# A change to a kernel

A Trainium2 kernel in raw Bass for eight cores. Each change is traced through the code before it is run; then its result is given, and at the end why.

## The inputs

From the reference program:

~~~python
kernel_name = 'mk_recurrent_d1_jaxref_1024_0486b5'
def setup_inputs(seed: int = 0):
    np.random.seed(seed)
    _w = jnp.asarray
    def _L0_attn_setup():
        import jax, jax.numpy as jnp
        import numpy as np
        NUM_HEADS = 16
        USE_MASKING = True
        NEG_INF = -1000000000.0
        key = jax.random.key(seed)
        k1, k2 = jax.random.split(key)
        B, S, D = (2, 2048, 1024)
        x = jax.random.normal(k1, (B, S, D), dtype=jnp.float32)
        qkv_weights = jax.random.normal(k2, (D, 3 * D), dtype=jnp.float32) * (1.0 / np.sqrt(D))
        return {'x': x, 'qkv_weights': qkv_weights}
    _L0_attn_in = _L0_attn_setup()
    def _L0_ffn_setup():
        import jax, jax.numpy as jnp
        import numpy as np
        B, S, IN, OUT = (4, 8192, 1024, 1024)
        EPS = 1e-06
        def _xla_quantized_matmul(x2d, weight_q, weight_scale):
            amax = jnp.max(jnp.abs(x2d), axis=-1, keepdims=True)
            x_scale = jnp.maximum(amax, EPS) / 127.0
            x_q = jnp.clip(jnp.round(x2d / x_scale), -128, 127).astype(jnp.int8)
            acc = jax.lax.dot_general(x_q, weight_q, (((1,), (1,)), ((), ())), preferred_element_type=jnp.int32)
            return acc.astype(jnp.float32) * x_scale * weight_scale[None, :]
        key = jax.random.key(seed)
        k1, k2, k3, k4 = jax.random.split(key, 4)
        x = jax.random.normal(k1, (B, S, IN), dtype=jnp.float32)
        weight_q = jax.random.randint(k2, (OUT, IN), -128, 128, dtype=jnp.int32).astype(jnp.int8)
        weight_scale = jax.random.uniform(k3, (OUT,), dtype=jnp.float32, minval=0.001, maxval=0.01)
        bias = jax.random.normal(k4, (OUT,), dtype=jnp.float32) * 0.01
        return {'x': x, 'weight_q': weight_q, 'weight_scale': weight_scale, 'bias': bias}
    _L0_ffn_in = _L0_ffn_setup()
    _d = {
        "L0_attn_x": _L0_attn_in["x"],
        "L0_attn_qkv_weights": _L0_attn_in["qkv_weights"],
        "L0_ffn_weight_q": _L0_ffn_in["weight_q"],
        "L0_ffn_weight_scale": _L0_ffn_in["weight_scale"],
        "L0_ffn_bias": _L0_ffn_in["bias"],
    }
    _x0 = _d["L0_attn_x"]
    _d["L0_attn_x"] = jax.random.normal(jax.random.fold_in(jax.random.key(seed), 1), (4, 4096, 1024), dtype=_x0.dtype)
    del _x0
    return _d
~~~

## The kernel

This version passes the check below. Parts that the changes do not touch are left out, as marked.

~~~python
import numpy as np
import ml_dtypes
import concourse.bass as bass
import concourse.mybir as mybir
from contextlib import ExitStack
from concourse.bass_utils import run_bass_kernel_spmd
F32 = mybir.dt.float32
BF16 = mybir.dt.bfloat16
I8 = mybir.dt.int8
AF = mybir.ActivationFunctionType
ALU = mybir.AluOpType
AX = mybir.AxisListType
# ... lines 13 to 36 stand in the diff
        self.place = {}
# ... lines 38 to 54 stand in the diff
        return (n - 4) % self.NT
    def residuals(self):
        seq, self.added = [], []
        for e in self.seq:
            seq.append(e)
            if e == self.begun:
                seq.extend((("res", 0), ("res", 1)))
            if e[0] in ("gt", "out"):
                self.added.append(e)
                seq.append(("res", len(self.added) + 1))
        self.seq = [e for e in seq if e[0] != "res" or e[1] < len(self.added)]
# ... lines 66 to 73 stand in the diff
                add(("tr", i + 1))
            add(("kk", i))
            if i + 3 < NT:
                add(("norm", i + 3))
            if i + NX < NT:
                add(("load", i + NX))
            if i >= 1:
                add(("scat", i - 1))
            if i + 4 < NT:
                add(("stats", i + 4))
            for at, kind in ((6, "wv"), (11, "wq"), (16, "w8"), (20, "cst")):
                if i == at:
                    add((kind,))
        add(("scat", NT - 1))
    def fillers(self):
        NT, NC, NU = self.NT, self.NC, len(self.units)
        at = {x: n for n, x in enumerate(self.units)}
# ... lines 91 to 116 stand in the diff
        later = []
        gated = set()
        outs = []
        now = {"u": -1, "ffn": -1}
        def later_upto(upto):
            for item in sorted(it for it in later if it[0] <= upto):
                if item not in later:
                    continue
                later.remove(item)
                kind, n = item[1]
                if kind == "th":
                    seq.append(("th", n))
                    later.append((now["u"] + 2, ("gate", n)))
                elif kind == "pq":
                    seq.append(item[1])
                    later.append((now["u"] + 2, ("xtq", n)))
                elif kind == "xtq":
                    pass
                elif kind != "gate":
                    seq.append(item[1])
                elif n >= 4:
                    seq.append(("gt", n))
                else:
                    seq.append(("gm", n))
                    gated.add(n)
                    flush()
        def all_later(kinds):
            while any(it[1][0] in kinds for it in later):
                later_upto(min(it[0] for it in later if it[1][0] in kinds))
        def flush():
            while outs and len(gated) == 4:
                seq.append(("out", outs.pop(0)))
        def prepare(n):
            if n + 1 < NT:
                later.append((now["u"] + 1, ("pl", n + 1)))
            if n < NT:
                for ahead, kind in ((1, "pn"), (3, "pm"), (5, "pq")):
                    later.append((now["u"] + ahead, (kind, n)))
        def begin(g):
            groups.remove(g)
            e = g["e"]
            if e[0] == "xt":
# ... lines 159 to 174 stand in the diff
            return 2.0 if e[0] == "xt" else 1.0
        def pace(u):
            most = 0.0
            w = sum(weight(e) for e in open_group)
            r, v = 0.0, u
            for g in groups:
                while v < g["by"] and v < NU:
                    r += room[v]
                    v += 1
                w += g["w"]
                most = max(most, w / max(r, 0.5))
            return most
        def may(g, u):
            if g["e"][0] in ("xt", "f"):
                first = next(h for h in groups if h["e"][0] in ("xt", "f"))
                if first is not g or g["e"][0] == "xt" and any(
                        it[1][0] == "pq" or it[1][0] == "xtq" for it in later):
                    return False
            return g["after"] < u
        def demand(e):
            while e not in have:
                if open_group:
                    step()
# ... lines 198 to 229 stand in the diff
                    if g is None:
                        credit = min(credit, 2.0)
                        break
                    if g["e"][0] == "f" and seq[-1] == ("xt", g["e"][1]):
                        credit = min(credit, 4.0)
                        break
                    begin(g)
                if credit < weight(open_group[0]):
                    break
                credit -= weight(open_group[0])
                step()
        while groups or open_group:
            if not open_group:
                begin(groups[0])
            step()
        all_later(("th", "gate"))
        while pend:
            av(pend.pop(0))
def build_program(S=4096):
    NT = S // 128
    NC = S // TC
# ... lines 251 to 258 stand in the diff
    wq_h = nc.dram_tensor("wq", [D, DL], F32, kind="ExternalInput").ap()
    wk_h = nc.dram_tensor("wk", [D, DL], F32, kind="ExternalInput").ap()
    wv_h = nc.dram_tensor("wv", [D, DL], F32, kind="ExternalInput").ap()
    w8_h = nc.dram_tensor("w8", [D, DL], I8, kind="ExternalInput").ap()
    wsc_h = nc.dram_tensor("wsc", [DL], F32, kind="ExternalInput").ap()
    bia_h = nc.dram_tensor("bia", [DL], F32, kind="ExternalInput").ap()
    idb_h = nc.dram_tensor("idb", [128, 128], BF16, kind="ExternalInput").ap()
    out_h = nc.dram_tensor("out", [S, DL], F32, kind="ExternalOutput").ap()
    stack = ExitStack()
    def sb(name, shape, dt, st=stack):
        return st.enter_context(nc.sbuf_tensor(name, shape, dt))
    def ps(name, shape, dt):
# ... lines 271 to 277 stand in the diff
    Wq = sb("Wq", [128, 8, DL], BF16)
    w8s = sb("w8s", [128, 8, DL], BF16)
    idb = sb("idb_s", [128, 128], BF16)
    nhalf = sb("nhalf", [128, 1], F32)
    mv = sb("mv", [128, NT, 2], F32)
    bnst = sb("bnst", [128, 2, 12], F32)
# ... lines 284 to 299 stand in the diff
    wkst = [w[:].rearrange("p k f -> p (k f)").bitcast(F32).rearrange("p (k f) -> p k f", f=DL)
            for w in (Wq, w8s)]
    eT = [sb(f"eT{i}", [128, 1024], BF16) for i in range(NE)]
    x2 = [sb(f"x2_{i}", [128, D], F32) for i in range(2)]
# ... lines 304 to 319 stand in the diff
    s_cst, s_id, s_st = sem("const_in"), sem("ident_in"), sem("out_at")
# ... lines 321 to 326 stand in the diff
    s_xn = [sem("act_xn"), sem("pool_xnb")]
    s_tr, s_xT, s_k, s_sca = sem("pe_tr"), sem("act_xnT"), sem("pe_k"), sem("dve_scatter")
    s_pn, s_pmx, s_pq1, s_pq = sem("pool_xn"), sem("dve_max"), sem("dve_quant1"), sem("dve_quant")
# ... lines 330 to 346 stand in the diff
    def sync_program(s):
        for e in plan.seq:
            if e[0] == "wk":
                for j in range(4):
                    s.dma_start(out=staged(j), in_=wk_h[256 * j:256 * j + 256, :].rearrange(
                        "(kk p) f -> p kk f", p=128)).then_inc(s_wk[j], 16)
            elif e[0] == "load":
                i = e[1]
# ... lines 355 to 357 left out
            elif e[0] == "pl":
                n, i = e[1], plan.token(e[1])
                if n < 2:
                    s.wait_ge(s_k, NT)
                else:
                    s.wait_ge(s_pq, n - 1)
                s.dma_start(out=x2[n % 2][:], in_=x_h[128 * i:128 * i + 128, :]).then_inc(s_x2[n % 2], 16)
            elif e[0] == "res":
                m = e[1]
                src, n = plan.added[m]
                if m >= 2:
                    s.wait_ge(s_res, m - 1)
                if src == "gt":
                    i = plan.token(n)
# ... lines 372 to 384 stand in the diff
    def pool_program(g):
        g.memset(nhalf[:], -0.5).then_inc(s_half, 1)
        for e in plan.seq:
            if e[0] == "wv":
                g.dma_start(**weights(Wv, wv_h)).then_inc(s_wv, 16)
            elif e[0] == "cast":
                for j in (1, 3):
                    g.wait_ge(s_wk[j], 16)
                    g.tensor_copy(Wk[:, 2 * j:2 * j + 2, :], staged(j)).then_inc(s_wkc[1], 1)
            elif e[0] == "wq":
                for h in (0, 1):
                    g.wait_ge(s_wkc[h], 2)
                g.dma_start(**weights(Wq, wq_h)).then_inc(s_wq, 16)
            elif e[0] == "w8":
                g.dma_start(**weights(w8s, w8_h)).then_inc(s_w8, 16)
            elif e[0] == "stats":
# ... lines 401 to 403 left out
                g.tensor_scalar_add(vpe[:, b:b + 1], mv[:, i, 1:2], EPS_LN).then_inc(s_vpe, 1)
# ... lines 405 to 409 left out
                g.tensor_scalar(nmr[:, i:i + 1], mv[:, i, 0:1], rstd[:, i:i + 1], -1.0,
                                ALU.mult, ALU.mult).then_inc(s_nmr, 1)
            elif e[0] == "norm" and e[1] % 2 == 1:
                i = e[1]
                if i >= 3:
                    g.wait_ge(s_tr, i - 2)
                g.wait_ge(s_nmr, i + 1)
                g.tensor_scalar(xnb[i % 3][:], xst[i % NX][:], rstd[:, i:i + 1], nmr[:, i:i + 1],
                                ALU.mult, ALU.add).then_inc(s_xn[1], 1)
            elif e[0] == "pn":
                n, i = e[1], plan.token(e[1])
# ... lines 421 to 433 stand in the diff
            elif e[0] in ("gt", "out"):
                m = plan.added.index(e)
                if e[0] == "gt":
# ... lines 437 to 444 stand in the diff
                g.tensor_tensor(a, a, r, ALU.add).then_inc(s_res, 1)
    def vector_program(v):
        v.memset(v_aug[:, :, :, 64:65], 2.0).then_inc(s_ones, 1)
        for e in plan.seq:
            if e[0] == "stats":
                i = e[1]
                b = i % 2
                v.wait_ge(s_x[i % NX], 16 * (i // NX + 1))
                for h in (0, 1):
                    v.bn_stats(bnst[:, b, 6 * h:6 * h + 6],
                               xst[i % NX][:, 512 * h:512 * h + 512]).then_inc(s_bn, 1)
                v.wait_ge(s_bn, 2 * i + 2)
# ... lines 457 to 466 stand in the diff
                v.wait_ge(s_pn, n + 1)
                v.reduce_max(amx[:, col], x2[n % 2][:], AX.X, apply_absolute_value=True).then_inc(s_pmx, 1)
                v.wait_ge(s_pmx, 4 * n + 1)
                v.tensor_scalar_max(amx[:, col], amx[:, col], EPS_Q).then_inc(s_pmx, 1)
                v.wait_ge(s_pmx, 4 * n + 2)
                v.tensor_scalar_mul(xsc[:, col], amx[:, col], INV127)
                v.reciprocal(qinv[:, col], amx[:, col]).then_inc(s_pmx, 1)
                v.wait_ge(s_pmx, 4 * n + 3)
                v.tensor_scalar_mul(qinv[:, col], qinv[:, col], 127.0).then_inc(s_pmx, 1)
            elif e[0] == "pq":
                n = e[1]
                v.wait_ge(s_pmx, 4 * n + 4)
                v.tensor_scalar(x2[n % 2][:], x2[n % 2][:], qinv[:, n:n + 1], MAGIC,
                                ALU.mult, ALU.add).then_inc(s_pq1, 1)
                v.wait_ge(s_pq1, n + 1)
                if n >= 1:
                    v.wait_ge(s_bank, plan.bank("xt", n - 1) + 1)
                v.tensor_scalar_sub(xqb[:], x2[n % 2][:], MAGIC).then_inc(s_pq, 1)
# ... lines 485 to 509 stand in the diff
                c, j = i // 4, i % 4
# ... lines 511 to 517 stand in the diff
                v.wait_ge(s_th, n + 1)
                v.scalar_tensor_tensor(gB[:, n, :], th[:], 1.0, z1[:],
# ... lines 520 to 539 stand in the diff
        a.dma_start(out=idb[:], in_=idb_h).then_inc(s_id, 16)
        for e in plan.seq:
            if e[0] == "cast":
                for j in (0, 2):
                    a.wait_ge(s_wk[j], 16)
                    a.activation(Wk[:, 2 * j:2 * j + 2, :], staged(j), AF.Copy).then_inc(s_wkc[0], 1)
            elif e[0] == "cst":
                a.dma_start(out=wscB[:], in_=wsc_h.partition_broadcast(128)).then_inc(s_cst, 16)
                a.dma_start(out=biaB[:], in_=bia_h.partition_broadcast(128)).then_inc(s_cst, 16)
            elif e[0] == "norm" and e[1] % 2 == 0:
                i = e[1]
                if i >= 3:
                    a.wait_ge(s_tr, i - 2)
                a.wait_ge(s_nmr, i + 1)
                a.activation(xnb[i % 3][:], xst[i % NX][:], AF.Identity, bias=nmr[:, i:i + 1],
                             scale=rstd[:, i:i + 1]).then_inc(s_xn[0], 1)
            elif e[0] == "tr":
                i = e[1]
# ... lines 558 to 564 stand in the diff
                a.wait_ge(s_z, i + 1)
# ... lines 566 to 587 stand in the diff
                    t.wait_ge(s_xT, i - 1)
                t.wait_ge(s_xn[i % 2], i // 2 + 1)
                for k in range(8):
                    ins = t.transpose(pv[:, 128 * k:128 * k + 128],
                                      xnb[i % 3][:, 128 * k:128 * k + 128], idb[:])
                ins.then_inc(s_tr, 1)
            elif e[0] == "kk":
# ... lines 595 to 598 left out
                        t.wait_ge(s_wkc[h], 2)
                if i >= 4:
                    t.wait_ge(s_sca, i - 3)
                t.wait_ge(s_xT, i + 1)
                for m in (0, 1):
                    for k in range(8):
                        for h in (0, 1):
# ... lines 606 to 674 stand in the diff
                    t.wait_ge(s_exp, u + 1)
# ... lines 676 to 693 stand in the diff
    with nc.Block() as block:
        @block.sync
        def _(s):
            sync_program(s)
        @block.gpsimd
        def _(g):
            pool_program(g)
# ... lines 701 to 712 left out
def _get_nc(S):
    if S not in _NC_CACHE:
        _NC_CACHE[S] = build_program(S)
    return _NC_CACHE[S]
def kernel(L0_attn_x, L0_attn_qkv_weights, L0_ffn_weight_q, L0_ffn_weight_scale,
           L0_ffn_bias):
    x = np.asarray(L0_attn_x)
    W = np.asarray(L0_attn_qkv_weights)
    w8 = np.asarray(L0_ffn_weight_q)
    wsc = np.asarray(L0_ffn_weight_scale)
    bia = np.asarray(L0_ffn_bias)
    B, S, D_ = x.shape
    assert D_ == D
    ident_b = np.eye(128, dtype=ml_dtypes.bfloat16)
    nc = _get_nc(S)
    in_maps = []
    for c in range(8):
        b, half = c // 2, c % 2
        hs = DL * half
        in_maps.append({
# ... lines 733 to 739 stand in the diff
            "bia": np.ascontiguousarray(bia[hs:hs + DL]),
            "idb": ident_b,
        })
    res = run_bass_kernel_spmd(nc, in_maps, core_ids=list(range(8)))
    out = np.empty((B, S, D), dtype=np.float32)
    for c in range(8):
        b, half = c // 2, c % 2
        out[b][:, DL * half:DL * half + DL] = np.asarray(res.results[c]["out"])
    return out
~~~

## The check

Each version is built for the chip and then run in the instruction-level simulator with its race detector on. The run must end, and the outputs must be finite and agree with the reference within bounds. A version can fail by a data race, a semaphore race, a deadlock, NaN or inf, wrong values, a read of memory that it has not written, or a refusal by the build. The simulator fills memory that was never written with NaN and refuses most reads of bytes that still belong to an earlier tile. The race detector takes semaphore waits and drains, with what follows from them, as order. Queue order serves between TensorE's matmuls and transposes, except in the row-tile case below; on another engine it does not order a compute instruction's write after an earlier compute instruction's read, whatever the distance. It also counts as data races, when nothing orders them, two engines on one PSUM bank and 32-partition quadrant, reads included; two matmuls from different row tiles of one tiling mode into one bank and quadrant; and two Pool instructions in which different Q7 cores both read or both write the same 16 partitions, the cores being counted from each operand's start partition. A wait on an engine's compute instruction covers its earlier compute instructions. Most reads of SBUF or PSUM bytes last written under another tensor's name are refused, padding included.

## Change 1, to the kernel above

~~~diff
--- before.py
+++ after.py
@@ -13,24 +13,26 @@
 D = 1024
 DL = 512
 NPAIR = 4
+NH = 8
 TC = 512
 EPS_LN = 1e-5
 EPS_Q = 1e-6
 INV127 = 1.0 / 127.0
 MAGIC = 12582912.0
-NE = 9
+NE = 6
+NQ = 5
 NX = 6
 FFN = (0, 0, 1, 3, 5, 7, 8, 8)
-LAG, HOLD = 3, 4
+LAG, HOLD = 3, 1
 class Plan:
     def __init__(self, NT, NC):
         self.NT, self.NC = NT, NC
         self.seq = []
-        self.units = [(c, P, jb) for c in range(NC) for P in range(NPAIR) for jb in range(4 * c + 4)]
-        self.group = {(c, P): n for n, (c, P) in enumerate((c, P) for c in range(NC) for P in range(NPAIR))}
+        self.units = [(c, h, w) for c in range(NC) for h in range(NH) for w in range(2 * c + 2)]
+        self.group = {(c, h): n for n, (c, h) in enumerate((c, h) for c in range(NC) for h in range(NH))}
         self.ends = {}
-        for u, (c, P, jb) in enumerate(self.units):
-            self.ends[c, P] = u
+        for u, (c, h, w) in enumerate(self.units):
+            self.ends[c, h] = u
         self.first_part()
         self.second_part()
         self.residuals()
@@ -38,17 +40,27 @@
         count = {}
         for e in self.seq:
             kind = e[0]
-            if kind in ("q", "f", "v") and e[-1] < 7:
+            if kind in ("q", "f", "v") and e[-2:] != (1, 7):
                 continue
-            key = e[:-1] if kind in ("q", "f", "v") else e
+            key = e[:-2] if kind in ("q", "f", "v") else e
             for name in (kind,) + (("bank",) if kind in ("q", "f", "v", "xt") else ()) + (
-                    ("gate",) if kind in ("gt", "gm", "out") else ()):
+                    ("gate",) if kind in ("gt", "gm", "out") else ()) + (
+                    ("nth",) if kind in ("q", "f", "v") else ()):
                 self.place[name, key] = count.get(name, 0)
                 count[name] = count.get(name, 0) + 1
     def at(self, *key):
         return self.place[key[0], key]
     def bank(self, *key):
         return self.place["bank", key]
+    def pieces(self, u):
+        c, h, w = self.units[u]
+        if w < 2 * c:
+            return ((2 * w, 0, 0), (2 * w + 1, 0, 512))
+        if w == 2 * c:
+            return ((4 * c, 0, 0), (4 * c + 3, 384, 128))
+        return ((4 * c + 1, 128, 0), (4 * c + 2, 256, 256))
+    def nth(self, *key):
+        return self.place["nth", key]
     def gate(self, *key):
         return self.place["gate", key]
     def token(self, n):
@@ -66,8 +78,8 @@
     def first_part(self):
         NT, add = self.NT, self.seq.append
         for e in (("load", 0), ("load", 1), ("wk",), ("load", 2), ("load", 3), ("load", 4), ("load", 5),
-                  ("stats", 0), ("stats", 1), ("cast",), ("norm", 0), ("norm", 1), ("stats", 2),
-                  ("stats", 3), ("norm", 2), ("tr", 0)):
+                  ("stats", 0), ("norm", 0), ("cast",), ("stats", 1), ("norm", 1), ("tr", 0), ("stats", 2),
+                  ("stats", 3), ("norm", 2)):
             add(e)
         for i in range(NT):
             if i + 1 < NT:
@@ -91,26 +103,24 @@
         groups = []
         for c in range(NC):
             for f in range(NPAIR):
-                by = at[c, f, 0] - 2
-                if f:
-                    by = min(by, at[c, 0, 4 * c + 3])
-                groups.append({"e": ("q", c, f), "w": 8.0, "by": by, "after": self.ends[c - 1, f] if c else -1})
+                by = min(at[c, 2 * f, 0] - 5, at[c, 0, 2 * c + 1] if f else NU)
+                before = NPAIR * c + f - NQ
+                after = self.ends[before // NPAIR, 2 * (before % NPAIR) + 1] if before >= 0 else -1
+                groups.append({"e": ("q", c, f), "w": 16.0, "by": by, "after": after})
             for j in range(4):
-                groups.append({"e": ("v", 4 * c + j), "w": 8.0, "by": at[c, 0, 4 * c + j], "after": -1})
-        dues = [at[c, 0, 0] + 4 * (4 * c + 4) * (j + 1) // FFN[c] - 4 for c in range(NC) for j in range(FFN[c])]
+                by = at[c, 0, 2 * c + (j in (1, 2))]
+                groups.append({"e": ("v", 4 * c + j), "w": 16.0, "by": by, "after": -1})
+        dues = [at[c, 0, 0] + NH * (2 * c + 2) * (j + 1) // FFN[c] - 4 for c in range(NC) for j in range(FFN[c])]
         for n, by in enumerate(dues):
-            after = self.ends[self.token(n) // 4, NPAIR - 1] + LAG if n >= 4 else -1
+            after = self.ends[self.token(n) // 4, NH - 1] + LAG if n >= 4 else -1
             groups.append({"e": ("xt", n), "w": 2.0, "by": by - 6, "after": -1})
-            groups.append({"e": ("f", n), "w": 8.0, "by": by, "after": after})
+            groups.append({"e": ("f", n), "w": 16.0, "by": by, "after": after})
         groups.sort(key=lambda g: g["by"])
         return groups
     def second_part(self):
         NT, NC, units, seq = self.NT, self.NC, self.units, self.seq
         NU = len(units)
-        room = []
-        for c, P, jb in units:
-            jj = jb - 4 * c
-            room.append((1.0, 0.5, 0.0, 0.0)[jj] if jj > 0 else 1.0)
+        room = [1.0 if w < 2 * c else 0.6 for c, h, w in units]
         groups = self.fillers()
         have = set()
         open_group = []
@@ -159,16 +169,16 @@
                 all_later(("pl", "pn", "pm", "pq"))
                 open_group.append(e)
             else:
-                open_group.extend(e + (k,) for k in range(8))
+                open_group.extend(e + (half, k) for half in (0, 1) for k in range(8))
         def step():
             e = open_group.pop(0)
-            if e[0] == "f" and e[2] == 7:
+            if e[0] == "f" and e[2:] == (0, 7):
                 all_later(("th", "gate"))
             seq.append(e)
             if e[0] == "xt":
                 prepare(e[1] + 1)
-            elif e[-1] == 7:
-                have.add(e[:-1])
+            elif e[-2:] == (1, 7):
+                have.add(e[:-2])
                 if e[0] == "f":
                     later.append((now["u"] + 4, ("th", e[1])))
         def weight(e):
@@ -198,32 +208,31 @@
                 else:
                     begin(next(g for g in groups if g["e"] == e))
         def av(u):
-            c, P, jb = units[u]
-            if P == 0:
-                demand(("v", jb))
+            c, h, w = units[u]
+            if h == 0:
+                for jb, o, base in self.pieces(u):
+                    demand(("v", jb))
             seq.append(("av", u))
-            if jb == 4 * c + 3:
-                seq.append(("no", self.group[c, P]))
-                if c == NC - 1:
-                    outs.append(self.group[c, P])
+            if w == 2 * c + 1:
+                seq.append(("no", self.group[c, h]))
+                if c == NC - 1 and h % 2:
+                    outs.append(h // 2)
                     flush()
         seq.append(("pl", 0))
         self.begun = seq[-1]
         prepare(0)
         pend = []
         credit = 0.0
-        for u in range(0, NU, 2):
-            c, P, jb = units[u]
-            now["u"] = u + 1
-            demand(("q", c, P))
-            for v in (u, u + 1):
-                seq.append(("sc", v))
-                pend.append(v)
-            if not any(units[v][2] == 4 * units[v][0] + 3 for v in pend[:-2]):
-                later_upto(u + 1)
+        for u, (c, h, w) in enumerate(units):
+            now["u"] = u
+            demand(("q", c, h // 2))
+            seq.append(("sc", u))
+            pend.append(u)
+            if not any(units[v][2] == 2 * units[v][0] + 1 for v in pend[:-1]):
+                later_upto(u)
             while len(pend) > LAG and not (units[pend[0]][2] == 0 and len(pend) <= LAG + HOLD):
                 av(pend.pop(0))
-            credit += (room[u] + room[u + 1]) * pace(u)
+            credit += room[u] * pace(u)
             while credit > 0.0:
                 if not open_group:
                     g = next((g for g in groups if may(g, u)), None)
@@ -251,8 +260,7 @@
     G = S // 64
     plan = Plan(NT, NC)
     units = plan.units
-    NG = len(plan.group)
-    chunk_pair = {n: cp for cp, n in plan.group.items()}
+    chunk_head = {n: ch for ch, n in plan.group.items()}
     nc = bass.Bass("TRN2", target_bir_lowering=False)
     x_h = nc.dram_tensor("x", [S, D], F32, kind="ExternalInput").ap()
     xr_h = nc.dram_tensor("xr", [S, DL], F32, kind="ExternalInput").ap()
@@ -271,7 +279,7 @@
         return stack.enter_context(nc.psum_tensor(name, shape, dt))
     def sem(name):
         return stack.enter_context(nc.semaphore(name))
-    kT = sb("kT", [128, NPAIR, S], BF16)
+    kT = sb("kT", [128, 4 * G, 64], BF16)
     v_aug = sb("v_aug", [128, NT, 8, 65], BF16)
     xnT = sb("xnT", [128, NC, 8, TC], BF16)
     Wv = sb("Wv", [128, 8, DL], BF16)
@@ -284,16 +292,14 @@
     vpe = sb("vpe", [128, 2], F32)
     rstd = sb("rstd", [128, NT], F32)
     nmr = sb("nmr", [128, NT], F32)
-    amx = sb("amx", [128, NT], F32)
-    qinv = sb("qinv", [128, NT], F32)
+    amx, qinv = mv[:, :, 0], mv[:, :, 1]
     xsc = sb("xsc", [128, NT], F32)
-    linv = sb("linv", [128, 2, 4], F32)
+    linv = [sb(f"linv{i}", [128, 4], F32) for i in range(2)]
     wscB = sb("wscB", [128, DL], F32)
     biaB = sb("biaB", [128, DL], F32)
-    qT = sb("qT", [128, NPAIR, TC], BF16)
+    qT = sb("qT", [128, 2, NQ, TC], BF16)
     first = ExitStack()
     Wk = sb("Wk", [128, 8, DL], BF16, first)
-    Wkv = Wk[:].rearrange("p k (q h d) -> p k q h d", q=NPAIR, h=2)
     xst = [sb(f"xst{i}", [128, D], F32, first) for i in range(NX)]
     xnb = [sb(f"xnb{i}", [128, D], BF16, first) for i in range(3)]
     first.close()
@@ -304,16 +310,16 @@
     xqb = sb("xqb", [128, D], BF16)
     xqT = [sb(f"xqT{i}", [128, 8, 128], BF16) for i in range(2)]
     gB = sb("gB", [128, 4, DL], BF16)
+    oS = [sb(f"oS{i}", [128, 4, 65], F32) for i in range(2)]
     z1 = sb("z1", [128, DL], F32)
     th = sb("th", [128, DL], F32)
     xres = [sb(f"xres{i}", [128, 512], F32) for i in range(2)]
     att = [xnT[:, c, :, :].rearrange("p k n -> p (k n)").bitcast(F32).rearrange(
         "p (t n) -> p t n", t=4) for c in range(NC)]
     sT = [ps(f"sT{i}", [128, 1024], F32) for i in range(2)]
-    O = ps("O", [128, 1024], F32)
-    pm = [ps(f"pm{i}", [128, 512], F32) for i in range(2)]
-    Ov = O[:].rearrange("p (h x) -> p h x", h=2)[:, :, 0:260].rearrange(
-        "p h (t e) -> p h t e", e=65)
+    O = ps("O", [128, 2, 512], F32)
+    pm = ps("pm", [128, 2, 512], F32)
+    pmb = pm[:].bitcast(BF16)
     s_wk = [sem(f"wk_in{j}") for j in range(4)]
     s_wv, s_wq, s_w8 = (sem(n) for n in ("wv_in", "wq_in", "w8_in"))
     s_wkc = [sem("act_wk"), sem("pool_wk")]
@@ -321,6 +327,7 @@
     s_x = [sem(f"x_in{i}") for i in range(NX)]
     s_x2 = [sem(f"x2_in{i}") for i in range(2)]
     s_xr = [sem(f"xr_in{i}") for i in range(2)]
+    s_qsw = [sem(f"q_swapped{i}") for i in range(NQ)]
     s_half, s_ones = sem("pool_nhalf"), sem("dve_ones")
     s_bn, s_agg = sem("dve_bnstats"), sem("dve_aggr")
     s_vpe, s_rst, s_nmr = sem("pool_vpe"), sem("pool_rstd"), sem("pool_nmr")
@@ -330,17 +337,19 @@
     s_bank, s_free = sem("pe_bank"), sem("dve_bank")
     s_z, s_th, s_gt1, s_gate = sem("pool_z"), sem("act_tanh"), sem("dve_gate1"), sem("dve_gate")
     s_sc, s_exp, s_msk, s_av = sem("pe_scores"), sem("act_exp"), sem("pool_mask"), sem("pe_av")
-    s_li, s_O, s_res = sem("dve_linv"), sem("dve_O"), sem("pool_out")
+    s_O, s_li, s_att, s_res = sem("dve_O"), sem("dve_linv"), sem("dve_att"), sem("pool_out")
+    s_half1 = sem("pe_half")
     def weights(dst, src):
         return dict(out=dst[:], in_=src.rearrange("(kk p) f -> p kk f", p=128))
     def rows(h, c, P):
         return h[TC * c:TC * c + TC, 128 * P:128 * P + 128].rearrange("(t p) d -> p t d", p=128)
-    def diagonal(u):
-        c, P, jb = units[u]
-        return jb - 4 * c
+    def qplace(c, f):
+        return (NPAIR * c + f) % NQ, (NPAIR * c + f) // NQ
+    def columns(b):
+        return slice(256 * (b % 2), 256 * (b % 2) + 256)
     masked = {}
-    for u in range(len(units)):
-        if diagonal(u) >= 0:
+    for u, (c, h, w) in enumerate(units):
+        if w >= 2 * c:
             masked[u] = len(masked)
     def staged(j):
         return wkst[j // 2][:, 2 * (j % 2):2 * (j % 2) + 2, :]
@@ -372,13 +381,19 @@
                     s.dma_start(out=xres[m % 2][:], in_=xr_h[128 * i:128 * i + 128, :]).then_inc(s_xr[m % 2], 16)
                 else:
                     s.dma_start(out=xres[m % 2][:].rearrange("p (t d) -> p t d", t=4),
-                                in_=rows(xr_h, *chunk_pair[n])).then_inc(s_xr[m % 2], 16)
+                                in_=rows(xr_h, NC - 1, n)).then_inc(s_xr[m % 2], 16)
+            elif e[0] == "q" and e[-2:] == (1, 7):
+                c, f = e[1:3]
+                p, n = qplace(c, f)
+                s.wait_ge(s_free, plan.bank("q", c, f) + 1)
+                for r in (0, 64):
+                    s.dma_start(out=qT[64 - r:128 - r, 1, p, :], in_=qT[r:r + 64, 0, p, :]).then_inc(s_qsw[p], 16)
             elif e[0] == "gt":
                 i = plan.token(e[1])
                 s.wait_ge(s_res, plan.added.index(e) + 1)
                 s.dma_start(out=out_h[128 * i:128 * i + 128, :], in_=att[i // 4][:, i % 4, :]).then_inc(s_st, 16)
             elif e[0] == "out":
-                c, P = chunk_pair[e[1]]
+                c, P = NC - 1, e[1]
                 s.wait_ge(s_res, plan.added.index(e) + 1)
                 s.dma_start(out=rows(out_h, c, P), in_=att[c][:, :, 128 * P:128 * P + 128]).then_inc(s_st, 16)
         s.wait_ge(s_st, 16 * NT)
@@ -421,13 +436,15 @@
                 g.wait_ge(s_x2[n % 2], 16 * (n // 2 + 1))
                 g.tensor_scalar(x2[n % 2][:], x2[n % 2][:], rstd[:, i:i + 1], nmr[:, i:i + 1],
                                 ALU.mult, ALU.add).then_inc(s_pn, 1)
-            elif e[0] == "f" and e[2] == 7:
+            elif e[0] == "f" and e[2:] == (1, 7):
                 g.wait_ge(s_free, plan.bank("f", e[1]) + 1)
                 g.tensor_tensor(z1[:], z1[:], biaB[:], ALU.add).then_inc(s_z, 1)
             elif e[0] == "sc" and e[1] in masked:
                 u = e[1]
-                o = 128 * diagonal(u)
-                dg = eT[u % NE][:].rearrange("p (b n) -> p b n", b=2)[:, :, o:o + 128]
+                (jb, o, base), (jb2, o2, base2) = plan.pieces(u)
+                apart = base2 + o2 - base - o
+                dg = eT[u % NE][:, base + o:base + o + 2 * apart].rearrange(
+                    "p (b n) -> p b n", b=2)[:, :, 0:128]
                 g.wait_ge(s_exp, u + 1)
                 g.affine_select(dg, dg, [[0, 2], [1, 128]], ALU.is_ge, 0.0, base=0,
                                 channel_multiplier=-1).then_inc(s_msk, 1)
@@ -437,8 +454,7 @@
                     i = plan.token(e[1])
                     a, r = att[i // 4][:, i % 4, :], xres[m % 2][:]
                 else:
-                    c, P = chunk_pair[e[1]]
-                    a = att[c][:, :, 128 * P:128 * P + 128]
+                    a = att[NC - 1][:, :, 128 * e[1]:128 * e[1] + 128]
                     r = xres[m % 2][:].rearrange("p (t d) -> p t d", t=4)
                 g.wait_ge(s_xr[m % 2], 16 * (m // 2 + 1))
                 g.wait_ge(s_gate, plan.gate(*e) + 1)
@@ -457,10 +473,9 @@
                 v.bn_aggr(mv[:, i, :], bnst[:, b, :]).then_inc(s_agg, 1)
             elif e[0] == "scat":
                 i = e[1]
-                kd = kT[:, :, :].rearrange("p q (d m) -> p q d m", m=G)
                 v.wait_ge(s_k, i + 1)
-                v.tensor_copy(kd[:, :, :, 2 * i:2 * i + 2], kbank(i).rearrange(
-                    "p (m q d) -> p q d m", m=2, q=NPAIR)).then_inc(s_sca, 1)
+                v.tensor_copy(kT[:, :, 2 * i:2 * i + 2], kbank(i).rearrange(
+                    "p (m a) -> p a m", m=2)).then_inc(s_sca, 1)
             elif e[0] == "pm":
                 n = e[1]
                 col = slice(n, n + 1)
@@ -485,25 +500,28 @@
             elif e[0] == "xt":
                 n, b = e[1], plan.bank(*e)
                 v.wait_ge(s_bank, b + 1)
-                v.tensor_copy(xqT[n % 2][:], pm[b % 2][:].bitcast(BF16).rearrange(
-                    "p (k f) -> p k f", k=8)).then_inc(s_free, 1)
-            elif e[0] == "v" and e[2] == 7:
-                i, b = e[1], plan.bank(*e[:2])
+                v.tensor_copy(xqT[n % 2][:].rearrange("p k (r t) -> p r k t", r=2),
+                              pmb[:, :, 512 * (b % 2):512 * (b % 2) + 512].rearrange(
+                                  "p r (k t) -> p r k t", k=8)).then_inc(s_free, 1)
+            elif e[0] == "v" and e[-2:] == (1, 7):
+                i, b = e[1], plan.bank(*e[:-2])
                 v.wait_ge(s_bank, b + 1)
-                v.tensor_copy(v_aug[:, i, :, 0:64], pm[b % 2][:].rearrange(
-                    "p (h e) -> p h e", h=8)).then_inc(s_free, 1)
-            elif e[0] == "q" and e[3] == 7:
-                b = plan.bank(*e[:3])
+                v.tensor_copy(v_aug[:, i, :, 0:64].rearrange("p (g h) e -> p g h e", g=2),
+                              pm[:, :, columns(b)].rearrange("p g (h e) -> p g h e", h=4)).then_inc(s_free, 1)
+            elif e[0] == "q" and e[-2:] == (1, 7):
+                c, f, b = e[1], e[2], plan.bank(*e[:-2])
                 v.wait_ge(s_bank, b + 1)
-                v.tensor_scalar_mul(qT[:, e[2], :], pm[b % 2][:], 0.125).then_inc(s_free, 1)
-            elif e[0] == "f" and e[2] == 7:
-                n, b = e[1], plan.bank(*e[:2])
+                v.tensor_copy(qT[:, 0, qplace(c, f)[0], :].rearrange("p (g n) -> p g n", g=2),
+                              pm[:, :, columns(b)]).then_inc(s_free, 1)
+            elif e[0] == "f" and e[-2:] == (1, 7):
+                n, b = e[1], plan.bank(*e[:-2])
                 v.wait_ge(s_bank, b + 1)
                 if n == 0:
                     v.wait_ge(s_cst, 32)
                 else:
                     v.wait_ge(s_gate, plan.gate("gt" if n > 4 else "gm", n - 1) + 1)
-                v.scalar_tensor_tensor(z1[:], pm[b % 2][:], xsc[:, n:n + 1], wscB[:],
+                v.scalar_tensor_tensor(z1[:].rearrange("p (g n) -> p g n", g=2), pm[:, :, columns(b)],
+                                       xsc[:, n:n + 1], wscB[:].rearrange("p (g n) -> p g n", g=2),
                                        ALU.mult, ALU.mult).then_inc(s_free, 1)
             elif e[0] == "gt":
                 n, i = e[1], plan.token(e[1])
@@ -511,7 +529,7 @@
                 v.wait_ge(s_th, n + 1)
                 v.scalar_tensor_tensor(th[:], th[:], 1.0, z1[:], ALU.add, ALU.mult).then_inc(s_gt1, 1)
                 v.wait_ge(s_gt1, n - 3)
-                v.wait_ge(s_O, NPAIR * c + NPAIR)
+                v.wait_ge(s_att, NH * c + NH)
                 v.tensor_tensor(att[c][:, j, :], att[c][:, j, :], th[:], ALU.mult).then_inc(s_gate, 1)
             elif e[0] == "gm":
                 n = e[1]
@@ -520,20 +538,23 @@
                                        ALU.add, ALU.mult).then_inc(s_gate, 1)
             elif e[0] == "no":
                 n = e[1]
-                c, P = chunk_pair[n]
-                v.wait_ge(s_av, plan.ends[c, P] + 1)
-                v.reciprocal(linv[:], Ov[:, :, :, 64]).then_inc(s_li, 1)
+                c, h = chunk_head[n]
+                v.wait_ge(s_av, plan.ends[c, h] + 1)
+                v.reduce_sum(oS[n % 2][:].rearrange("p t e -> p (t e)"),
+                             O[:, :, 0:260].rearrange("p r n -> p n r"), AX.X).then_inc(s_O, 1)
+                v.wait_ge(s_O, n + 1)
+                v.reciprocal(linv[n % 2][:], oS[n % 2][:, :, 64]).then_inc(s_li, 1)
                 v.wait_ge(s_li, n + 1)
-                if P == 0:
+                if h == 0:
                     v.wait_ge(s_bank, 1 + max([plan.bank("q", c, f) for f in range(NPAIR)]
                                               + [plan.bank("v", 4 * c + j) for j in range(4)]))
-                v.tensor_tensor(att[c][:, :, 128 * P:128 * P + 128].rearrange(
-                    "p t (h e) -> p h t e", h=2), Ov[:, :, :, 0:64],
-                    linv[:].unsqueeze(3).to_broadcast([128, 2, 4, 64]), ALU.mult).then_inc(s_O, 1)
+                v.tensor_tensor(att[c][:, :, 64 * h:64 * h + 64], oS[n % 2][:, :, 0:64],
+                                linv[n % 2][:].unsqueeze(2).to_broadcast([128, 4, 64]),
+                                ALU.mult).then_inc(s_att, 1)
             elif e[0] == "out":
-                c, P = chunk_pair[e[1]]
-                a = att[c][:, :, 128 * P:128 * P + 128]
-                v.wait_ge(s_O, e[1] + 1)
+                P = e[1]
+                a = att[NC - 1][:, :, 128 * P:128 * P + 128]
+                v.wait_ge(s_att, NH * (NC - 1) + 2 * P + 2)
                 v.wait_ge(s_gate, plan.gate("gm", 3) + 1)
                 v.tensor_tensor(a, a, gB[:, :, 128 * P:128 * P + 128], ALU.mult).then_inc(s_gate, 1)
     def scalar_program(a):
@@ -558,7 +579,7 @@
                 c, j = i // 4, i % 4
                 a.wait_ge(s_tr, i + 1)
                 a.activation(xnT[:, c, :, 128 * j:128 * j + 128],
-                             pm[i % 2][:].bitcast(BF16).rearrange("p (k f) -> p k f", k=8),
+                             pmb[:, i % 2, :].rearrange("p (k f) -> p k f", k=8),
                              AF.Copy).then_inc(s_xT, 1)
             elif e[0] == "th":
                 i = e[1]
@@ -566,22 +587,35 @@
                 a.activation(th[:], z1[:], AF.Tanh, scale=0.5).then_inc(s_th, 1)
             elif e[0] == "sc":
                 u = e[1]
-                o = 128 * max(0, diagonal(u))
+                (jb, o, base), (jb2, o2, base2) = plan.pieces(u)
+                used = slice(base + o, base2 + 512)
                 a.wait_ge(s_sc, u + 1)
-                a.activation(eT[u % NE][:].rearrange("p (b n) -> p b n", b=2)[:, :, o:512],
-                             sT[u % 2][:].rearrange("p (b n) -> p b n", b=2)[:, :, o:512],
-                             AF.Exp).then_inc(s_exp, 1)
+                a.activation(eT[u % NE][:, used], sT[u % 2][:, used], AF.Exp, scale=0.125).then_inc(s_exp, 1)
     def tensor_program(t):
         def bank_free(b):
             if b >= 2:
                 t.wait_ge(s_free, b - 1)
             else:
-                t.wait_ge(s_xT, NT - 1 + b)
+                t.wait_ge(s_xT, NT)
+        def group(e, left, right):
+            half, k = e[-2:]
+            b, n = plan.bank(*e[:-2]), plan.nth(*e[:-2])
+            if half == 1 and k == 0:
+                t.wait_ge(s_half1, 2 * n + 2)
+            for r in (0, 1):
+                g = r ^ half
+                ins = t.matmul(pm[:, g, columns(b)], left[64 * r:64 * r + 64],
+                               right[64 * r:64 * r + 64, 256 * g:256 * g + 256],
+                               start=(half == 0 and k == 0), stop=(half == 1 and k == 7))
+                if half == 0 and k == 7:
+                    ins.then_inc(s_half1, 1)
+            if half == 1 and k == 7:
+                ins.then_inc(s_bank, 1)
         exps = 0
         for e in plan.seq:
             if e[0] == "tr":
                 i = e[1]
-                pv = pm[i % 2][:].bitcast(BF16)
+                pv = pmb[:, i % 2, :]
                 if i == 0:
                     t.wait_ge(s_id, 16)
                 if i >= 2:
@@ -606,69 +640,61 @@
                             ins = t.matmul(
                                 kbank(i)[64 * h:64 * h + 64, 256 * m:256 * m + 256],
                                 xnT[:, c, k, 128 * j + 64 * m:128 * j + 64 * m + 64],
-                                Wkv[:, k, :, h, :], start=(k == 0), stop=(k == 7))
+                                Wk[:, k, 256 * h:256 * h + 256], start=(k == 0), stop=(k == 7))
                 ins.then_inc(s_k, 1)
             elif e[0] == "xt":
-                i, b = e[1], plan.bank(*e)
-                pv = pm[b % 2][:].bitcast(BF16)
+                n, b = e[1], plan.bank(*e)
                 bank_free(b)
-                t.wait_ge(s_pq, i + 1)
+                t.wait_ge(s_pq, n + 1)
                 for k in range(8):
-                    ins = t.transpose(pv[:, 128 * k:128 * k + 128],
-                                      xqb[:, 128 * k:128 * k + 128], idb[:])
+                    for r in (0, 1):
+                        at = 512 * (b % 2) + 64 * k
+                        ins = t.transpose(pmb[:, r, at:at + 64],
+                                          xqb[64 * r:64 * r + 64, 128 * k:128 * k + 128],
+                                          idb[64 * r:64 * r + 64, 64 * r:64 * r + 64])
                 ins.then_inc(s_bank, 1)
             elif e[0] == "v":
-                i, k = e[1:]
-                b = plan.bank("v", i)
-                if k == 0:
-                    bank_free(b)
+                i, half, k = e[1:]
+                if half == 0 and k == 0:
+                    bank_free(plan.bank("v", i))
                     if i == 0:
                         t.wait_ge(s_wv, 16)
-                ins = t.matmul(pm[b % 2][:], xnT[:, i // 4, k, 128 * (i % 4):128 * (i % 4) + 128],
-                               Wv[:, k, :], start=(k == 0), stop=(k == 7))
-                if k == 7:
-                    ins.then_inc(s_bank, 1)
+                group(e, xnT[:, i // 4, k, 128 * (i % 4):128 * (i % 4) + 128], Wv[:, k, :])
             elif e[0] == "q":
-                c, f, k = e[1:]
-                b = plan.bank("q", c, f)
-                if k == 0:
-                    bank_free(b)
+                c, f, half, k = e[1:]
+                if half == 0 and k == 0:
+                    bank_free(plan.bank("q", c, f))
                     if c == 0 and f == 0:
                         t.wait_ge(s_wq, 16)
-                ins = t.matmul(pm[b % 2][:], Wq[:, k, 128 * f:128 * f + 128], xnT[:, c, k, :],
-                               start=(k == 0), stop=(k == 7))
-                if k == 7:
-                    ins.then_inc(s_bank, 1)
+                group(e, Wq[:, k, 128 * f:128 * f + 128], xnT[:, c, k, :])
             elif e[0] == "f":
-                i, k = e[1:]
-                b = plan.bank("f", i)
-                if k == 0:
-                    if i == 0:
+                n, half, k = e[1:]
+                if half == 0 and k == 0:
+                    if n == 0:
                         t.wait_ge(s_w8, 16)
-                    t.wait_ge(s_free, max(b - 1, plan.bank("xt", i) + 1))
-                ins = t.matmul(pm[b % 2][:], xqT[i % 2][:, k, :], w8s[:, k, :],
-                               start=(k == 0), stop=(k == 7))
-                if k == 7:
-                    ins.then_inc(s_bank, 1)
+                    t.wait_ge(s_free, max(plan.bank("f", n) - 1, plan.bank("xt", n) + 1))
+                group(e, xqT[n % 2][:, k, :], w8s[:, k, :])
             elif e[0] == "sc":
                 u = e[1]
-                c, P, jb = units[u]
-                o = 128 * max(0, diagonal(u))
+                c, h, w = units[u]
+                p, n = qplace(c, h // 2)
                 if u == 0:
                     t.wait_ge(s_sca, NT)
                 if u >= 2 and u - 1 > exps:
                     t.wait_ge(s_exp, u - 1)
                     exps = u - 1
-                if jb == 0:
-                    t.wait_ge(s_free, plan.bank("q", c, P) + 1)
-                for h in (0, 1):
-                    ins = t.matmul(sT[u % 2][:, 512 * h + o:512 * h + 512],
-                                   kT[64 * h:64 * h + 64, P, 128 * jb:128 * jb + 128],
-                                   qT[64 * h:64 * h + 64, P, o:512], start=True, stop=True)
+                if w == 0 and h % 2 == 0:
+                    t.wait_ge(s_qsw[p], 32 * n + 32)
+                for jb, o, base in plan.pieces(u):
+                    r = jb % 2
+                    at = 32 * h + 2 * (jb // 2)
+                    ins = t.matmul(sT[u % 2][:, base + o:base + 512],
+                                   kT[64 * r:64 * r + 64, at:at + 2, :].rearrange("p a m -> p (a m)"),
+                                   qT[64 * r:64 * r + 64, int(r != h % 2), p, o:512], start=True, stop=True)
                 ins.then_inc(s_sc, 1)
             elif e[0] == "av":
                 u = e[1]
-                c, P, jb = units[u]
+                c, h, w = units[u]
                 if u in masked:
                     t.wait_ge(s_msk, masked[u] + 1)
                 elif u + 1 > exps:
@@ -676,18 +702,19 @@
                     exps = u + 1
                 if u == 0:
                     t.wait_ge(s_ones, 1)
-                elif jb == 0:
-                    t.wait_ge(s_O, plan.group[c, P])
-                if P == 0:
-                    t.wait_ge(s_free, plan.bank("v", jb) + 1)
-                for h in (0, 1):
-                    for it in range(max(0, diagonal(u)), 4):
-                        ins = t.matmul(
-                            O[:, 512 * h + 65 * it:512 * h + 65 * it + 65],
-                            eT[u % NE][:, 512 * h + 128 * it:512 * h + 128 * it + 128],
-                            v_aug[:, jb, 2 * P + h, :],
-                            start=(jb == 0 and it == 0), stop=(jb == 4 * c + it),
-                            skip_group_check=True)
+                elif w == 0:
+                    t.wait_ge(s_O, plan.group[c, h])
+                if h == 0:
+                    t.wait_ge(s_free, 1 + max(plan.bank("v", jb) for jb, o, base in plan.pieces(u)))
+                for jb, o, base in plan.pieces(u):
+                    for it in range(o // 128, 4):
+                        for r in (0, 1):
+                            ins = t.matmul(
+                                O[:, r, 65 * it:65 * it + 65],
+                                eT[u % NE][64 * r:64 * r + 64, base + 128 * it:base + 128 * it + 128],
+                                v_aug[64 * r:64 * r + 64, jb, h, :],
+                                start=(jb == 0 and it == 0), stop=(jb == 4 * c + min(it, 2)),
+                                skip_group_check=True)
                 ins.then_inc(s_av, 1)
     def kbank(i):
         return sT[i // 2 % 2][:, 512 * (i % 2):512 * (i % 2) + 512]
@@ -733,7 +760,8 @@
             "x": np.ascontiguousarray(x[b]),
             "xr": np.ascontiguousarray(x[b][:, hs:hs + DL]),
             "wq": np.ascontiguousarray(W[:, hs:hs + DL]),
-            "wk": np.ascontiguousarray(W[:, D + hs:D + hs + DL]),
+            "wk": np.ascontiguousarray(W[:, D + hs:D + hs + DL].reshape(D, NH, 16, 2, 2).transpose(
+                0, 3, 1, 2, 4).reshape(D, DL)),
             "wv": np.ascontiguousarray(W[:, 2 * D + hs:2 * D + hs + DL]),
             "w8": np.ascontiguousarray(w8[hs:hs + DL, :].T),
             "wsc": np.ascontiguousarray(wsc[hs:hs + DL]),
~~~

### Trace

Step 1. The diff, in order.
- Constants: `NE` 9 to 6, new `NH`, `NQ = 5`, `HOLD` 1. Units become (chunk, head, window).
- `Plan`: group events end in (half, k). New `pieces` and `nth`.
- `first_part`: stats, norm and cast are reordered.
- `fillers` and `second_part`: new weights, due points, one unit per trip.
- Buffers: `kT` reshaped, `amx`/`qinv` become views of `mv`, `linv` a list, `qT` [128,2,5,512], `oS` added.
- PSUM: `O` and `pm` become [128,2,512]; `pmb` is the bf16 view of `pm`.
- Semaphores: `s_qsw`, `s_att`, `s_half1` added; `s_O` and `s_li` change order.
- Sync: two DMAs per q group swap the partition halves of `qT`.
- Pool: mask view. Vector: evacuations read `pm[:, :, columns(b)]`; `no` sums two banks into `oS`. Scalar: Exp carries scale 0.125.
- Tensor: `group`, `xt`, `sc`, `av` run as two 64-row tiles. Host: `wk` columns permuted.

Step 2. Does SBUF still fit? Permanent bytes per partition: `v_aug` 33280, `kT` 32768, `xnT` 65536, `Wv`, `Wq` and `w8s` 24576, `idb` 256, `nhalf` 4, `mv` 256, `bnst` 96, `vpe` 8, `rstd`, `nmr` and `xsc` 384, `linv` 32, `wscB` and `biaB` 4096, `qT` 10240. The sum is 171532. The second region is `eT` 12288, `x2` 8192, `xqb` 2048, `xqT` 4096, `gB` 4096, `oS` 2080, `z1` and `th` 4096, `xres` 4096, in all 40992. The total is 212524 against about 208 KiB. The first region (8192 + 24576 + 6144 = 38912) is smaller than the second. Rounding the few small tensors up to 32 bytes adds about 120. It fits, narrowly.

Step 3. Are the aliases `amx, qinv = mv[:, :, 0], mv[:, :, 1]` safe? Pool reads `mv` for `vpe` and `nmr` in the first part. `pm` on the vector engine waits `s_pn, n + 1`, a later Pool instruction, so those reads are covered. The bytes keep the name `mv`. Nothing is wrong here.

Step 4. Do score tiles from different row tiles share a bank? Off the diagonal the pieces are (2w, base 0) on row tile 0, bank 0, and (2w+1, base 512) on row tile 1, bank 1. At w = 2c: block 4c, row 0, columns 0 to 512; block 4c+3, row 1, columns 384+128 = 512 to 640. At w = 2c+1: block 4c+1, row 1, columns 128 to 512; block 4c+2, row 0, columns 512 to 768. The banks are distinct each time. Unit u+2 reuses the buffer after `t.wait_ge(s_exp, u - 1)` in its own numbering, which waits for the exp of u-2 and therefore follows its scores. The Exp slice 0:640 or 128:768 is written in full.

Step 5. The mask: for w = 2c, `apart` is 512, giving blocks 0:128 and 512:640. For w = 2c+1, `apart` is 384, giving 128:256 and 512:640. Both are the diagonal 128-squares. `av` puts row tile r into `O[:, r, ...]`, one bank each, started at jb 0, it 0. The last diagonal window supplies blocks 4c+1 and 4c+2, which agrees with `4 * c + min(it, 2)`. `s_O` holds the next head's first `av` until the reduction has read both banks. `eT` reuse at distance 6 has at most five pending units, so `av` u-6 precedes `sc` u on the PE, which the exp waits for.

Step 6. Within one filler group, `g = r ^ half`. In half 0, row tile 0 writes bank 0 and row tile 1 bank 1; in half 1 they cross. Both tiles increment `s_half1` at k = 7 of half 0, and half 1 starts with `t.wait_ge(s_half1, 2 * n + 2)`. For n = 0 this waits for 2, for n = 1 for 4. Groups are emitted one at a time, so the count agrees. Inside a group the crossing is ordered.

Step 7. What orders one group against the next? Formerly group b used `pm[b % 2]`, its own bank, and `t.wait_ge(s_free, b - 1)` meant that group b-2 had been evacuated. Now `columns(b)` is columns 0:256 or 256:512 of both banks, so every group touches bank 0 and bank 1. The wait in `bank_free` is still `s_free >= b - 1`, evacuations 0 to b-2. Group b may therefore start while group b-1 is still being evacuated.

Step 8. Does another wait happen to separate neighbours? At u = 0, `demand(("q", 0, 0))` emits q(0,0), bank 0 in order, then `sc` 0, whose `t.wait_ge(s_qsw[p], 32 * n + 32)` follows that evacuation. Group 0 is thus closed off. Next come the fillers: q(0,1) is due at min(4-5, 1) = -1, and v0 and v3 are due at 0. All have `after` = -1, below u = 0, so `may` admits them. With due points at or before the current unit, `pace` divides by 0.5 or little more: 16 of weight for q(0,1) alone gives at least 32, and v0 and v3 bring more. Credit covers several groups, so q(0,1), b = 1, is followed by a v group, b = 2, in the same trip, with no `sc` between.

Step 9. The semaphores for that pair: b = 2 waits `s_free >= 1`, met by q(0,0). q(0,1) ends with `ins.then_inc(s_bank, 1)`, and the vector engine then runs `v.tensor_copy(qT[:, 0, ...], pm[:, :, columns(b)])` over columns 256:512 of both banks. The PE meanwhile issues v with `start=True` into columns 0:256 of both banks, on all 128 partitions. `s_half1` is a PE count and says nothing of the vector engine. Nothing orders the copy with those matmuls. The Trainium skill's PSUM page says that a TensorE write and a VectorE read of one bank and quadrant collide even at disjoint columns, so separate columns are no defence.

Step 10. The same boundary has a second conflict. The last matmuls of q(0,1), half 1, put row tile 1 into bank 0; the first of v puts row tile 0 into bank 0. Queue order does not serve across row tiles, and no wait on `s_bank` stands between. The PSUM page states that different row tiles may not access one bank at once.

Step 11. Is the pattern confined to one pair? Even if the credit loop had emitted nothing, `av(0)` demands v0 and v3 back to back, with the same b-1 wait. An `xt` also writes `pmb[:, r, ...]` in both banks behind `bank_free`. Only `f`, through `plan.bank("xt", n) + 1`, waits for its `xt` predecessor's evacuation. So the exposure recurs throughout the run.

Step 12. Other operands: the `xt` transposes take 64 rows and a 64-by-64 identity at the same start partition, output from partition 0. The reduction has one PSUM input, as the PSUM page allows. `out` waits `s_att` for both of its heads. No build refusal or cycle appears in the printed lines.

Step 13. Weighing: the unordered PE write and vector read on shared `pm` banks (steps 7 to 9), with the row-tile conflict (step 10), is met at the first adjacent filler groups on any schedule. The values would probably be right in plain execution, since the columns are disjoint and each finished group needs no more accumulation. The forecast is that the race detector stops this version with a PSUM bank conflict.

Verdict before the run: it fails with a data race (chance of passing: 6 in 100).

### Result

The version failed with a data race.

~~~text
PsumBankConflict: PSUM bank conflict (core 0): PE WRITE(pm) and the earlier PE WRITE(pm) both use PSUM bank 6, partitions 0-31, and nothing orders them: the earlier instruction is PE instruction #1346 and engine PE is only synchronized with PE instructions through #1330. PSUM collision: two Tensor Engine matmuls from different row tiles (stationary operands at SBUF partitions 64 and 0, tiling mode 64x128) write the same PSUM bank quadrant (partitions 0-127 and 0-127) without ordering. The PE array runs different row tiles of one tiling mode concurrently; on trn2 this is NRT error 1004 (PSUM_COLLISION) at 4 or more fp32 columns per matmul and silently wrong sums at 1-2 columns.
Prior Instruction I-5455 :  PE Matmult out=[dt.float32@pm_set+256:[[1024, 128], [1, 256]]] in=[dt.bfloat16@xnT_set+2100736:[[32768, 64], [1, 256]], dt.bfloat16@Wq_set+265856:[[4096, 64], [1, 128]]] start_tensor_calc=False stop_tensor_calc=True tile_size=(64, 128) tile_position=(64, 0)  update:S[pe_bank]++1
Current Instruction I-5458 :  PE Matmult out=[dt.float32@pm_set:[[1024, 128], [1, 256]]] in=[dt.bfloat16@Wv_set:[[4096, 64], [1, 256]], dt.bfloat16@xnT_set:[[32768, 64], [1, 128]]] start_tensor_calc=True stop_tensor_calc=False tile_size=(64, 128) tile_position=(0, 0) 
~~~

## Trying a fix

Step 10 found this: q's last matmul (I-5455, row 64, `Wq`, `pm` bank 6) meets v's first (I-5458, row 0, `Wv`) unordered. Every group, `f` included, must wait for its direct predecessor's evacuation, which closes steps 7 to 11 too.

~~~diff
--- before.py
+++ after.py
@@ -594,6 +594,6 @@
     def tensor_program(t):
         def bank_free(b):
-            if b >= 2:
-                t.wait_ge(s_free, b - 1)
+            if b >= 1:
+                t.wait_ge(s_free, b)
             else:
                 t.wait_ge(s_xT, NT)
@@ -673,5 +673,5 @@
                     if n == 0:
                         t.wait_ge(s_w8, 16)
-                    t.wait_ge(s_free, max(plan.bank("f", n) - 1, plan.bank("xt", n) + 1))
+                    t.wait_ge(s_free, plan.bank("f", n))
                 group(e, xqT[n % 2][:, k, :], w8s[:, k, :])
             elif e[0] == "sc":
~~~

Evacuation b-1 waits for `s_bank` b, so `s_free >= b` orders group b after both row tiles and the vector read of group b-1. For `f`, its bank number is already at least the bank of `xt` plus one. The new risk is a cycle with the `no` event that waits for the chunk's q and v groups; those are due units earlier. A hidden second fault is the larger doubt. Chance of passing: 80 in 100.

The patched version passed the check.

The run confirms that the two waits leave no reported race or deadlock, and the values pass; the patched version was not run on a chip. The patch cures the fault. Each group now waits for the one before it, so the overlap of a group's matmuls with the previous evacuation is given up, while score and value matmuls may still run there. The two column halves of `columns(b)` no longer buy overlap. Neither hunk was tested alone.

## Why change 1 failed

The rule comes from the check's text, the Trainium skill's PSUM page and the message: queue order does not serve between matmuls of different row tiles of one tiling mode that write one bank and quadrant, so they need a wait. The kernel before the change also had `b - 1`, but gave each group its own bank, `pm[b % 2]`, and ran the filler matmuls over all 128 rows, without row tiles. A chip is harmed too: the matmuls here write 256 columns each, and at 4 or more the collision is error 1004.

The trace in hindsight. The forecast of a data race was right. Step 10 named the reported pair, and the operands confirm step 8's order, `q(0,1)` then `v(0)`. Steps 7 to 9 put first the vector copy against the PE write. The code leaves that pair unordered too, but the message does not report it; the patched version orders it through `t.wait_ge(s_free, b)`.

The sums in step 2 hold when recounted: 171532, 40992, 212524.

Step 13's "The values would probably be right in plain execution" is false for a chip: the PSUM page says that colliding reads mostly return wrong data, and that a row-tile collision raises 1004. The deciding steps 7, 9 and 10 hold.

To carry over. When a change splits matmuls into row tiles and makes every group use both PSUM banks, recheck each bank-free wait at the group boundary: a wait one group behind, enough for alternating banks, no longer orders either the row tiles or the evacuation.
